# A change to a kernel

A Trainium2 kernel in raw Bass. Each change is traced through the code before it is run; then its result is given, and at the end why.

## The inputs

From the reference program:

~~~python
kernel_name = 'mk_flamingo_gated_d1_seqx_r8_158b79'
~~~

The reference program's inputs, by name, type and shape:

~~~text
x: float32 [4, 256, 256]
ctx_512: float32 [4, 256, 64]
g_xattn: float32 [1]
g_ffn: float32 [1]
L0_xattn_W_k: float32 [64, 64]
L0_xattn_b_k: float32 [64]
L0_xattn_ln_gamma: float32 [256]
L0_xattn_ln_beta: float32 [256]
L0_ffn_gate_weight: float32 [16, 256]
L0_ffn_e_score_correction_bias: float32 [16]
L0_ffn_gate_w: float32 [16, 128, 256]
L0_ffn_up_w: float32 [16, 128, 256]
L0_ffn_down_w: float32 [16, 256, 128]
L0_ffn_sh_gate_w: float32 [256, 256]
L0_ffn_sh_up_w: float32 [256, 256]
L0_ffn_sh_down_w: float32 [256, 256]
~~~

## The kernel

This version passes the check below.

~~~python
from contextlib import ExitStack
import concourse.bass as bass
from concourse import mybir
F32 = mybir.dt.float32
F32R = mybir.dt.float32r
ALU = mybir.AluOpType
ACT = mybir.ActivationFunctionType
AX = mybir.AxisListType
P = 128
B, S, D = 4, 256, 256
CD = 64
E, FE = 16, 128
FS = 256
GROUPS, TOPK_GROUPS, TOPK = 4, 2, 4
ROUTED_SCALE = 2.5
NT = B * S // P
HALF = 4
HTOK = HALF * P
C = D // P
NSH = FS // P
NF = NSH + E
WCOL = 2 * C * P + D
GU = 2 * C * P
SIM_SCALE = float(D) ** -0.5
LN_EPS, SIM_EPS = 1e-5, 1e-6
PEN = float(2.0 ** 127)
OUT_OF_GROUP = -PEN / 2
WEIGHTED_LAST = (NSH, NSH + 1)
V_GAMMA, V_BETA, V_BIAS, V_GATES = 0, S, 2 * S, 2 * S + E
VROW = 2 * S + E + 2
def build(nc, x, ctxw, vecs, route_w, w_packed, out):
    x_v = x.rearrange("(t p) d -> p t d", p=P)
    out_v = out.rearrange("(t p) d -> p t d", p=P)
    w_v = w_packed.rearrange("n p c -> p n c")
    weight_rows = nc.dram_tensor("weight_rows", (2 * E, HTOK), F32, kind="Internal").ap()
    with ExitStack() as ctx:
        def sb(name, shape, dt=F32):
            return ctx.enter_context(nc.sbuf_tensor(name, shape, dt))
        def sem(name):
            return ctx.enter_context(nc.semaphore(name))
        bank = [ctx.enter_context(nc.psum_tensor(f"bank{i}", [P, 512], F32)) for i in range(8)]
        gate_ps, up_ps = bank[0:2], bank[2:4]
        acc_ps = [bank[4:6], bank[6:8]]
        kv_ps, kvT_ps = bank[4], [bank[5], bank[6], bank[5], bank[5]]
        lnT_ps = [bank[0], bank[1], bank[6], bank[7]]
        qT_ps = [bank[2], bank[3], bank[6], bank[7]]
        sim_ps = [bank[0], bank[1], bank[6], bank[7]]
        hT_ps = [bank[2], bank[3], bank[6], bank[7]]
        logitT_ps, logit_ps = [bank[4], bank[6]], [bank[5], bank[7]]
        first_row_ps = bank[6]
        fin_ps = [bank[4], bank[5], bank[0], bank[1]]
        ident = sb("ident", [P, P])
        before = sb("before", [P, GROUPS, GROUPS])
        zeros = sb("zeros", [P, HTOK], F32R)
        half_neg = sb("half_neg", [P, 2])
        vec = sb("vec", [P, VROW])
        gamma, beta = vec[:, V_GAMMA:V_GAMMA + S], vec[:, V_BETA:V_BETA + S]
        gamma_scaled = sb("gamma_scaled", [P, S])
        gates = sb("gates", [P, 2])
        cw = sb("cw", [CD + 1, B * S + CD])
        gw = sb("gw", [P, C, E])
        gw_parts = sb("gw_parts", [P, C, 2 * E], F32R)
        kv = sb("kv", [P, NT, CD])
        kvT = sb("kvT", [CD, B * S])
        xs = sb("xs", [P, NT, D])
        ln = sb("ln", [P, NT, D])
        lnT = sb("lnT", [P, B, C, S])
        qT = sb("qT", [CD, B, S])
        centred = sb("centred", [P, NT, S])
        logit = sb("logit", [P, NT, S])
        prob = sb("prob", [P, NT, S])
        x1 = sb("x1", [P, NT, D])
        hid = ln
        hT_hi = sb("hT_hi", [P, 2, C, HTOK], F32R)
        hT_lo = sb("hT_lo", [P, 2, C, HTOK], F32R)
        stats = sb("stats", [P, 3, NT, 6])
        meanvar = sb("meanvar", [P, 3, NT, 2])
        var_eps = sb("var_eps", [P, 3, NT])
        rstd = sb("rstd", [P, 3, NT])
        shift = sb("shift", [P, HALF])
        neg_max = sb("neg_max", [P, NT])
        exp_sum = sb("exp_sum", [P, NT])
        exp_rec = sb("exp_rec", [P, NT])
        attn_scale = sb("attn_scale", [P, NT])
        logitT = sb("logitT", [2 * E, 2, HTOK])
        route_logit = sb("route_logit", [P, 2, HALF, E])
        inv_score = sb("inv_score", [P, 2, HALF, E])
        score = sb("score", [P, NT, E])
        choice = sb("choice", [P, HALF, E])
        pairs = sb("pairs", [P, HALF * GROUPS, 6])
        gscore = sb("gscore", [P, HALF, GROUPS])
        beats = sb("beats", [P, HALF, GROUPS * GROUPS])
        ties = sb("ties", [P, HALF, GROUPS * GROUPS])
        rank = sb("rank", [P, HALF * GROUPS])
        masked = sb("masked", [P, HALF, E])
        top8 = sb("top8", [P, HALF, 8])
        replaced = sb("replaced", [P, HALF, E])
        picked = sb("picked", [P, HALF, E])
        pick_w = sb("pick_w", [P, HALF, E])
        w_sum = sb("w_sum", [P, HALF])
        w_rec = sb("w_rec", [P, HALF])
        w_tok = sb("w_tok", [P, 2, E, HALF])
        w_blk = sb("w_blk", [P, 2, E * HALF])
        w_raw = sb("w_raw", [P, NF, WCOL])
        w_hi, w_lo = sb("w_hi", [P, 2, WCOL], F32R), sb("w_lo", [P, 2, WCOL], F32R)
        w_row = sb("w_row", [P, 2, HTOK])
        silu_g = sb("silu_g", [P, 2, HTOK])
        weighted = sb("weighted", [P, 2, HTOK])
        act_f = sb("act_f", [P, 2, HTOK])
        act_hi, act_lo = sb("act_hi", [P, 2, HTOK], F32R), sb("act_lo", [P, 2, HTOK], F32R)
        ffnT = sb("ffnT", [P, 2, C, HTOK])
        x_in = [sem(f"x_in{b}") for b in range(B)]
        ctxw_in, vec_in, gw_in = sem("ctxw_in"), sem("vec_in"), sem("gw_in")
        w_in = [sem(f"w_in{i}") for i in range(2)]
        row_in = [sem(f"row_in{i}") for i in range(2)]
        rows_out = [sem(f"rows_out{c}") for c in range(2)]
        out_done = sem("out_done")
        ident_ready, consts_ready = sem("ident_ready"), sem("consts_ready")
        gates_ready, zeros_ready, warm_done = sem("gates_ready"), sem("zeros_ready"), sem("warm_done")
        kv_done, kvT_done = sem("kv_done"), sem("kvT_done")
        kv_ready, kvT_ready = sem("kv_ready"), sem("kvT_ready")
        dve_order = sem("dve_order")
        var_ready, rstd_ready = sem("var_ready"), sem("rstd_ready")
        def per_batch(name):
            return [sem(f"{name}{b}") for b in range(B)]
        ln_ready, lnT_done, lnT_ready = per_batch("ln_ready"), per_batch("lnT_done"), per_batch("lnT_ready")
        qT_done, qT_ready = per_batch("qT_done"), per_batch("qT_ready")
        sim_done, sim_read = per_batch("sim_done"), per_batch("sim_read")
        logits_ready, scale_ready, x1_ready = per_batch("logits_ready"), per_batch("scale_ready"), per_batch("x1_ready")
        max_ready, exp_ready = per_batch("max_ready"), per_batch("exp_ready")
        hid_ready, hT_done = per_batch("hid_ready"), per_batch("hT_done")
        hThi_ready, hTlo_ready = per_batch("hThi_ready"), per_batch("hTlo_ready")
        scaled_ready, gamma_ready, shift_ready = sem("scaled_ready"), sem("gamma_ready"), sem("shift_ready")
        gwhi_ready, gwlo_ready = sem("gwhi_ready"), sem("gwlo_ready")
        logitT_done, logitT_ready = sem("logitT_done"), sem("logitT_ready")
        logit_done, route_logit_ready, score_ready = sem("logit_done"), sem("route_logit_ready"), sem("score_ready")
        weights_ready, blk_ready, first_row_done = sem("weights_ready"), sem("blk_ready"), sem("first_row_done")
        hi_gu, hi_d = sem("hi_gu"), sem("hi_d")
        lo_gu, lo_d = sem("lo_gu"), sem("lo_d")
        gate_done, up_done, down_done = sem("gate_done"), sem("up_done"), sem("down_done")
        silu_done, weighted_done = sem("silu_done"), sem("weighted_done")
        act_done, acthi_done, actlo_done = sem("act_done"), sem("acthi_done"), sem("actlo_done")
        ffn0_ready, ffn1_ready = sem("ffn0_ready"), sem("ffn1_ready")
        fin_done, res_ready = sem("fin_done"), sem("res_ready")
        block = ctx.enter_context(nc.Block())
        def tiles(b):
            return (2 * b, 2 * b + 1)
        def batch_cols(b):
            return slice(b % 2 * S, (b % 2 + 1) * S)
        def spans(first):
            return (slice(0, S), slice(S, HTOK)) if first == 2 * NF - 1 else (slice(0, HTOK),)
        def summed(b):
            return NF if b < 2 else 2 * NF + 1
        def each_step(eng, step, between):
            def straight(first, last):
                for k in range(first, last):
                    step(k, k % 2, k)
                    for piece in between.get(k, ()):
                        piece()
            def loop(first, last):
                with eng.Fori(first // 2, last // 2) as j:
                    for s in range(2):
                        step(2 * j + s, s, first)
            straight(0, NF + 2)
            loop(NF + 2, 2 * NF - 2)
            straight(2 * NF - 2, 2 * NF)
        @block.sync
        def _(sp):
            def load_slice(n, par):
                sp.dma_start(w_raw[:, bass.ds(n, 1), :], w_v[:, bass.ds(n, 1), :]).then_inc(w_in[par], 16)
            def load_row(row, par):
                sp.dma_start(w_row[:, par, :], weight_rows[bass.ds(row, 1), :].partition_broadcast(P)
                             .rearrange("p o t -> p (o t)")).then_inc(row_in[par], 16)
            def write_rows(h):
                sp.wait_ge(blk_ready, h + 1)
                rows = weight_rows[h * E:(h + 1) * E, :].rearrange("(c n) (t q k) -> c q (n t) k", c=2, q=4, k=32)
                for c in range(2):
                    sp.dma_start(rows[c], w_blk[:, h, 32 * c:32 * c + 32]).then_inc(rows_out[c], 16)
            for b in range(B):
                sp.dma_start(xs[:, 2 * b:2 * b + 2, :], x_v[:, 2 * b:2 * b + 2, :]).then_inc(x_in[b], 16)
            ahead = 8
            for n in range(ahead):
                if n >= 2:
                    sp.wait_ge(w_in[n % 2], 16 * (n // 2))
                load_slice(n, n % 2)
            write_rows(0)
            sp.wait_ge(rows_out[0], 16)
            load_row(1, 1)
            sp.wait_ge(rows_out[1], 16)
            with sp.Fori(ahead // 2, NF // 2) as j:
                for s in range(2):
                    sp.wait_ge(w_in[s], 16 * j)
                    load_slice(2 * j + s, s)
                    sp.wait_ge(act_done, 2 * j + (s + 1 - ahead + NSH))
                    load_row(2 * j + (s + 2 - ahead), s)
            with sp.Fori(NF // 2, NF // 2 + (E - 2 - (NF - ahead)) // 2) as j:
                for s in range(2):
                    sp.wait_ge(act_done, 2 * j + (s + 1 - ahead + NSH))
                    load_row(2 * j + (s + 2 - ahead), s)
            write_rows(1)
            for c in range(2):
                sp.wait_ge(rows_out[c], 32)
            with sp.Fori(E // 2, E) as j:
                for s in range(2):
                    sp.wait_ge(act_done, 2 * j + (s - 1 + 2 * NSH))
                    load_row(2 * j + s, s)
            for b in range(B):
                sp.wait_ge(res_ready, b + 1)
                sp.dma_start(out_v[:, 2 * b:2 * b + 2, :], x1[:, 2 * b:2 * b + 2, :]).then_inc(out_done, 16)
            sp.wait_ge(out_done, 16 * B)
        @block.gpsimd
        def _(pool):
            nc.gpsimd.memset(half_neg[:], -0.5).then_inc(consts_ready, 1)
            nc.gpsimd.memset(ident[:], 0.0).then_inc(ident_ready, 1)
            pool.wait_ge(ident_ready, 1)
            nc.gpsimd.affine_select(out=ident[:], in_=ident[:], compare_op=ALU.not_equal, fill=1.0,
                                    base=0, pattern=[[-1, P]], channel_multiplier=1).then_inc(ident_ready, 1)
            nc.gpsimd.memset(before[:], 0.0).then_inc(consts_ready, 1)
            pool.wait_ge(consts_ready, 2)
            for g in range(GROUPS):
                nc.gpsimd.memset(before[:, g, g:g + 1], 0.5 - TOPK_GROUPS).then_inc(consts_ready, 1)
                if g >= 1:
                    nc.gpsimd.memset(before[:, g, 0:g], 1.0).then_inc(consts_ready, 1)
            roots = [0]
            def root(layer, b):
                roots[0] += 1
                pool.wait_ge(var_ready, roots[0])
                t = slice(2 * b, 2 * b + 2)
                nc.gpsimd.tensor_tensor(rstd[:, layer, t], var_eps[:, layer, t], half_neg[:], ALU.pow)\
                  .then_inc(rstd_ready, 1)
            def low(k, n, par, cols, high, done):
                pool.wait_ge(high, k + 1)
                nc.gpsimd.tensor_tensor(w_lo[:, par, cols], w_raw[:, bass.ds(n, 1), cols].rearrange("p o c -> p (o c)"),
                                        w_hi[:, par, cols].bitcast(F32), ALU.subtract).then_inc(done, 1)
            def low_gu(k, n, par):
                low(k, n, par, slice(0, GU), hi_gu, lo_gu)
            def low_d(k, n, par):
                low(k, n, par, slice(GU, WCOL), hi_d, lo_d)
            def step(k, par, first):
                base = 0 if first + 2 < NF else NF
                if first + 2 < 2 * NF:
                    low_gu(k + 2, k + (2 - base), par)
                base = 0 if first + 1 < NF else NF
                if first + 1 < 2 * NF:
                    low_d(k + 1, k + (1 - base), 1 - par)
            for b in range(B):
                root(0, b)
            pool.wait_ge(gwhi_ready, 1)
            nc.gpsimd.tensor_tensor(gw_parts[:, :, E:2 * E], gw[:], gw_parts[:, :, 0:E].bitcast(F32), ALU.subtract)\
              .then_inc(gwlo_ready, 1)
            low_gu(0, 0, 0)
            root(1, 0)
            root(1, 1)
            pool.wait_ge(scaled_ready, 1)
            nc.gpsimd.tensor_tensor(x1[:, 3, :], prob[:, 3, :], xs[:, 3, :], ALU.add).then_inc(x1_ready[1], 1)
            root(2, 0)
            root(2, 1)
            pool.wait_ge(hid_ready[1], 2)
            low_d(0, 0, 0)
            low_gu(1, 1, 1)
            root(1, 2)
            each_step(pool, step, {2: [lambda: root(1, 3)], 8: [lambda: root(2, 2)], 10: [lambda: root(2, 3)]})
        @block.scalar
        def _(act):
            act.dma_start(cw[:], ctxw).then_inc(ctxw_in, 16)
            act.dma_start(vec[:], vecs.partition_broadcast(P).rearrange("p o v -> p (o v)")).then_inc(vec_in, 16)
            act.dma_start(gw[:], route_w.rearrange("(c p) e -> p c e", p=P)).then_inc(gw_in, 16)
            def high(n, par, cols, done):
                nc.scalar.copy(w_hi[:, par, cols], w_raw[:, bass.ds(n, 1), cols].rearrange("p o c -> p (o c)"))\
                  .then_inc(done, 1)
            def high_gu(k, n, par, landed, free=True):
                if landed is not None:
                    act.wait_ge(w_in[par], landed)
                if free:
                    act.wait_ge(up_done, k - 1)
                high(n, par, slice(0, GU), hi_gu)
            def high_d(k, n, par, free=True):
                if free:
                    act.wait_ge(down_done, k - 1)
                high(n, par, slice(GU, WCOL), hi_d)
            def kvT_copy(b):
                act.wait_ge(kvT_done, b + 1)
                nc.scalar.copy(kvT[:, b * S:(b + 1) * S], kvT_ps[b][0:CD, batch_cols(b)]).then_inc(kvT_ready, 1)
            def kv_copy(h):
                act.wait_ge(kv_done, h + 1)
                nc.scalar.copy(kv[:, HALF * h:HALF * h + HALF, :].rearrange("p t d -> p (t d)"),
                               kv_ps[:, 0:HALF * CD]).then_inc(kv_ready, 1)
            def ln_copy(b):
                act.wait_ge(lnT_done[b], 1)
                nc.scalar.copy(lnT[:, b, :, :].rearrange("p c t -> p (c t)"), lnT_ps[b][:, :])\
                  .then_inc(lnT_ready[b], 1)
            def q_copy(b):
                act.wait_ge(qT_done[b], 1)
                nc.scalar.copy(qT[:, b, :], qT_ps[b][0:CD, 0:S]).then_inc(qT_ready[b], 1)
            def softmax_exp(b):
                act.wait_ge(max_ready[b], 1)
                for t in tiles(b):
                    nc.scalar.activation(prob[:, t, :], logit[:, t, :], ACT.Exp, bias=neg_max[:, t:t + 1],
                                         accum_out=exp_sum[:, t:t + 1]).then_inc(exp_ready[b], 1)
            def hidden_high(b):
                act.wait_ge(hT_done[b], 1)
                nc.scalar.copy(hT_hi[:, b // 2, :, b % 2 * S:(b % 2 + 1) * S],
                               hT_ps[b][:, :].rearrange("p (c t) -> p c t", c=C)).then_inc(hThi_ready[b], 1)
            def logitT_copy(h):
                act.wait_ge(logitT_done, h + 1)
                nc.scalar.copy(logitT[:, h, :], logitT_ps[h][0:2 * E, :]).then_inc(logitT_ready, 1)
            def logit_exp(h):
                act.wait_ge(route_logit_ready, h + 1)
                nc.scalar.activation(inv_score[:, h, :, :], route_logit[:, h, :, :], ACT.Exp, scale=-1.0)\
                  .then_inc(score_ready, 1)
            def step(k, par, first):
                act.wait_ge(gate_done, k + 1)
                if first >= 2:
                    act.wait_ge(act_done, k - 1)
                nc.scalar.activation(silu_g[:, par, :], gate_ps[par][:, :], ACT.Silu).then_inc(silu_done, 1)
                if first in table_change:
                    table_change[first]()
                base = 0 if first + 2 < NF else NF
                if first + 2 < 2 * NF:
                    high_gu(k + 2, k + (2 - base), par, None if base else 8 * (k + (2 - par)) + 16)
                base = 0 if first + 1 < NF else NF
                if first + 1 < 2 * NF:
                    high_d(k + 1, k + (1 - base), 1 - par, first >= 1)
            def ffn_copy(b):
                act.wait_ge(down_done, summed(b))
                nc.scalar.copy(ffnT[:, b // 2, 0, batch_cols(b)], acc_ps[b // 2][0][:, batch_cols(b)])\
                  .then_inc(ffn0_ready, 1)
            table_change = {6: lambda: (softmax_exp(2), softmax_exp(3)), 15: lambda: logit_exp(1)}
            kv_copy(0)
            kvT_copy(0)
            kvT_copy(1)
            act.wait_ge(vec_in, 16)
            nc.scalar.activation(gates[:], vec[:, V_GATES:V_GATES + 2], ACT.Tanh).then_inc(gates_ready, 1)
            nc.scalar.activation(gamma_scaled[:], gamma, ACT.Copy, scale=SIM_SCALE).then_inc(gamma_ready, 1)
            act.wait_ge(gw_in, 16)
            nc.scalar.copy(gw_parts[:, :, 0:E], gw[:]).then_inc(gwhi_ready, 1)
            ln_copy(0)
            ln_copy(1)
            q_copy(0)
            high_gu(0, 0, 0, 16, False)
            kv_copy(1)
            q_copy(1)
            kvT_copy(2)
            act.wait_ge(shift_ready, 1)
            for t in range(HALF, NT):
                nc.scalar.activation(ln[:, t, :], xs[:, t, :], ACT.Identity, scale=rstd[:, 0, t:t + 1],
                                     bias=shift[:, t - HALF:t - HALF + 1]).then_inc(ln_ready[t // 2], 1)
            softmax_exp(0)
            kvT_copy(3)
            ln_copy(2)
            ln_copy(3)
            softmax_exp(1)
            q_copy(2)
            q_copy(3)
            act.wait_ge(scale_ready[1], 1)
            nc.scalar.activation(prob[:, 3, :], prob[:, 3, :], ACT.Copy, scale=attn_scale[:, 3:4])\
              .then_inc(scaled_ready, 1)
            high_d(0, 0, 0, False)
            high_gu(1, 1, 1, 16, False)
            hidden_high(0)
            hidden_high(1)
            logitT_copy(0)
            logit_exp(0)
            each_step(act, step, {
                12: [lambda: hidden_high(2), lambda: hidden_high(3)],
                13: [lambda: logitT_copy(1)],
                NF: [lambda: ffn_copy(0), lambda: ffn_copy(1)],
            })
            ffn_copy(2)
            ffn_copy(3)
        @block.vector
        def _(dve):
            order = [0]
            def mark(ins):
                order[0] += 1
                ins.then_inc(dve_order, 1)
                return order[0]
            def link(ins):
                dve.wait_ge(dve_order, mark(ins))
            def mean_var(layer, b, source, scale2, eps):
                marks = [mark(nc.vector.bn_stats(stats[:, layer, t, :], source(t))) for t in tiles(b)]
                for t, stats_done in zip(tiles(b), marks):
                    dve.wait_ge(dve_order, stats_done)
                    ins = nc.vector.bn_aggr(meanvar[:, layer, t, :], stats[:, layer, t, :])
                link(ins)
                ts = slice(2 * b, 2 * b + 2)
                nc.vector.tensor_scalar(var_eps[:, layer, ts], meanvar[:, layer, ts, 1], scale2, eps,
                                        ALU.mult, ALU.add).then_inc(var_ready, 1)
            def normalise(layer, b, n_root, source, dst, ready):
                dve.wait_ge(rstd_ready, n_root)
                for t in tiles(b):
                    nc.vector.tensor_scalar(dst[:, t, :], source[:, t, :], meanvar[:, layer, t, 0:1],
                                            rstd[:, layer, t:t + 1], ALU.subtract, ALU.mult).then_inc(ready[b], 1)
            def x_stats(b):
                dve.wait_ge(x_in[b], 16)
                mean_var(0, b, lambda t: xs[:, t, :], 1.0, LN_EPS)
            def sim_of(b, t):
                return sim_ps[b][:, (t % 2) * S:(t % 2 + 1) * S]
            def sim_stats(b):
                dve.wait_ge(sim_done[b], 1)
                mean_var(1, b, lambda t: sim_of(b, t), SIM_SCALE ** 2, SIM_EPS)
            def sim_centre(b):
                for t in tiles(b):
                    nc.vector.scalar_tensor_tensor(centred[:, t, :], sim_of(b, t), meanvar[:, 1, t, 0:1], gamma_scaled[:],
                                                   ALU.subtract, ALU.mult).then_inc(sim_read[b], 1)
            def sim_logits(b, n_root):
                dve.wait_ge(rstd_ready, n_root)
                dve.wait_ge(sim_read[b], 2)
                for t in tiles(b):
                    ins = nc.vector.scalar_tensor_tensor(logit[:, t, :], centred[:, t, :], rstd[:, 1, t:t + 1], beta,
                                                         ALU.mult, ALU.add)
                link(ins)
                ts = slice(2 * b, 2 * b + 2)
                nc.vector.tensor_reduce(neg_max[:, ts], logit[:, ts, :], AX.X, ALU.max, negate=True)\
                  .then_inc(max_ready[b], 1)
            def attention_scale(b):
                ts = slice(2 * b, 2 * b + 2)
                dve.wait_ge(exp_ready[b], 2)
                link(nc.vector.reciprocal(exp_rec[:, ts], exp_sum[:, ts]))
                nc.vector.tensor_scalar(attn_scale[:, ts], exp_rec[:, ts], gates[:, 0:1], None, ALU.mult)\
                  .then_inc(scale_ready[b], 1)
            def residual(b, ts=None):
                dve.wait_ge(scale_ready[b], 1)
                for t in ts or tiles(b):
                    nc.vector.scalar_tensor_tensor(x1[:, t, :], prob[:, t, :], attn_scale[:, t:t + 1], xs[:, t, :],
                                                   ALU.mult, ALU.add).then_inc(x1_ready[b], 1)
            def x1_stats(b):
                dve.wait_ge(x1_ready[b], 2)
                mean_var(2, b, lambda t: x1[:, t, :], 1.0, LN_EPS)
            def hidden_low(b):
                dve.wait_ge(hThi_ready[b], 1)
                cols = slice(b % 2 * S, (b % 2 + 1) * S)
                nc.vector.tensor_tensor(hT_lo[:, b // 2, :, cols], hT_ps[b][:, :].rearrange("p (c t) -> p c t", c=C),
                                        hT_hi[:, b // 2, :, cols].bitcast(F32), ALU.subtract)\
                  .then_inc(hTlo_ready[b], 1)
            def step(k, par, first):
                dve.wait_ge(silu_done, k + 1)
                gated = silu_g
                late = first in WEIGHTED_LAST
                if not late and not (first < NSH or NF <= first < NF + NSH):
                    routed = k + (1 - NSH if first < NF else 1 - 2 * NSH)
                    dve.wait_ge(row_in[par], 8 * (routed - (1 - par)))
                    nc.vector.tensor_tensor(weighted[:, par, :], silu_g[:, par, :], w_row[:, par, :], ALU.mult)\
                      .then_inc(weighted_done, 1)
                    dve.wait_ge(weighted_done, routed - len(WEIGHTED_LAST))
                    gated = weighted
                dve.wait_ge(up_done, k + 1)
                if first >= 2:
                    dve.wait_ge(actlo_done, k - 1)
                if first >= 2:
                    dve.wait_ge(down_done, k - 1)
                if not late:
                    for toks in spans(first):
                        nc.vector.tensor_tensor(act_hi[:, par, toks], up_ps[par][:, toks], gated[:, par, toks],
                                                ALU.mult).then_inc(acthi_done, 1)
                for toks in spans(first):
                    ins = nc.vector.tensor_tensor(act_f[:, par, toks], up_ps[par][:, toks], gated[:, par, toks],
                                                  ALU.mult)
                    if not late:
                        ins.then_inc(act_done, 1)
                if late:
                    link(ins)
                    if first == NSH:
                        dve.wait_ge(first_row_done, 1)
                        row = first_row_ps[:, :]
                    else:
                        dve.wait_ge(row_in[par], 16)
                        row = w_row[:, par, :]
                    ins = nc.vector.tensor_tensor(act_f[:, par, :], act_f[:, par, :], row, ALU.mult)
                    ins.then_inc(act_done, 1)
                    dve.wait_ge(act_done, k + 1)
                    nc.vector.tensor_copy(act_hi[:, par, :], act_f[:, par, :]).then_inc(acthi_done, 1)
                for s, toks in enumerate(spans(first)):
                    dve.wait_ge(acthi_done, k + (s + 1))
                    dve.wait_ge(act_done, k + (s + 1))
                    nc.vector.tensor_tensor(act_lo[:, par, toks], act_f[:, par, toks],
                                            act_hi[:, par, toks].bitcast(F32), ALU.subtract).then_inc(actlo_done, 1)
            member = choice[:].rearrange("p t (g m) -> p (t g) m", g=GROUPS)
            def add_logits(h):
                dve.wait_ge(logit_done, h + 1)
                both = logit_ps[h][:, 0:HALF * 2 * E].rearrange("p (t r e) -> p t e r", r=2, e=E)
                nc.vector.tensor_reduce(route_logit[:, h, :, :], both, AX.X, ALU.add).then_inc(route_logit_ready, 1)
            def score_groups(h):
                dve.wait_ge(score_ready, h + 1)
                bias = vec[:, V_BIAS:V_BIAS + E].unsqueeze(1).to_broadcast([P, HALF, E])
                link(nc.vector.tensor_scalar(inv_score[:, h], inv_score[:, h], 1.0, None, ALU.add))
                link(nc.vector.reciprocal(score[:, HALF * h:HALF * h + HALF, :], inv_score[:, h]))
                link(nc.vector.tensor_tensor(choice[:], score[:, HALF * h:HALF * h + HALF, :], bias, ALU.add))
                nc.vector.tensor_tensor(pairs[:, :, 0:3], member[:, :, 0:3], member[:, :, 1:4], ALU.add)
                nc.vector.tensor_tensor(pairs[:, :, 3:5], member[:, :, 0:2], member[:, :, 2:4], ALU.add)
                link(nc.vector.tensor_tensor(pairs[:, :, 5:6], member[:, :, 0:1], member[:, :, 3:4], ALU.add))
                link(nc.vector.tensor_reduce(gscore[:].rearrange("p t g -> p (t g)"), pairs[:], AX.X, ALU.max))
            def rank_groups():
                def grid(a):
                    return a.rearrange("p t (g h) -> p t g h", g=GROUPS)
                other = gscore[:].unsqueeze(2).to_broadcast([P, HALF, GROUPS, GROUPS])
                own = gscore[:].unsqueeze(3).to_broadcast([P, HALF, GROUPS, GROUPS])
                nc.vector.tensor_tensor(grid(beats[:]), other, own, ALU.is_gt)
                link(nc.vector.tensor_tensor(grid(ties[:]), other, own, ALU.is_equal))
                earlier = before[:].rearrange("p g h -> p (g h)").unsqueeze(1).to_broadcast([P, HALF, GROUPS * GROUPS])
                link(nc.vector.tensor_tensor(ties[:], ties[:], earlier, ALU.mult))
                link(nc.vector.tensor_tensor(beats[:], beats[:], ties[:], ALU.add))
                link(nc.vector.tensor_reduce(rank[:], beats[:].rearrange("p t (g h) -> p (t g) h", g=GROUPS),
                                             AX.X, ALU.add))
            def mask_groups():
                link(nc.vector.scalar_tensor_tensor(masked[:].rearrange("p t (g m) -> p (t g) m", g=GROUPS),
                                                    rank[:].unsqueeze(2).to_broadcast([P, HALF * GROUPS, E // GROUPS]),
                                                    -PEN, member, ALU.mult, ALU.min))
                for t in range(HALF):
                    ins = nc.vector.max(top8[:, t, :], masked[:, t, :])
                link(ins)
                link(nc.vector.memset(top8[:, :, TOPK:8], OUT_OF_GROUP))
                for t in range(HALF):
                    ins = nc.vector.match_replace(replaced[:, t, :], top8[:, t, :], masked[:, t, :], OUT_OF_GROUP)
                link(ins)
            def pick_experts(h):
                link(nc.vector.tensor_tensor(picked[:], masked[:], replaced[:], ALU.not_equal))
                link(nc.vector.tensor_tensor(pick_w[:], picked[:], score[:, HALF * h:HALF * h + HALF, :], ALU.mult))
                link(nc.vector.tensor_reduce(w_sum[:], pick_w[:], AX.X, ALU.add))
                link(nc.vector.tensor_scalar(w_sum[:], w_sum[:], 1.0 / ROUTED_SCALE, 1e-20 / ROUTED_SCALE,
                                             ALU.mult, ALU.add))
                link(nc.vector.reciprocal(w_rec[:], w_sum[:]))
                ins = nc.vector.tensor_tensor(w_tok[:, h, :, :].rearrange("p e t -> p t e"), pick_w[:],
                                              w_rec[:].unsqueeze(2).to_broadcast([P, HALF, E]), ALU.mult)
                ins.then_inc(weights_ready, 1)
                dve.wait_ge(weights_ready, h + 1)
                nc.vector.transpose(w_blk[:, h, :], w_tok[:, h, :, :].rearrange("p e t -> p (e t)"))\
                  .then_inc(blk_ready, 1)
            def ffn_copy(b):
                dve.wait_ge(down_done, summed(b))
                nc.vector.tensor_copy(ffnT[:, b // 2, 1, batch_cols(b)], acc_ps[b // 2][1][:, batch_cols(b)])\
                  .then_inc(ffn1_ready, 1)
            def result(b):
                dve.wait_ge(fin_done, b + 1)
                own = x1[:, 2 * b:2 * b + 2, :].rearrange("p t d -> p (t d)")
                nc.vector.scalar_tensor_tensor(own, fin_ps[b][:, :], gates[:, 1:2], own, ALU.mult, ALU.add)\
                  .then_inc(res_ready, 1)
            nc.vector.memset(zeros[:].bitcast(F32), 0.0).then_inc(zeros_ready, 1)
            x_stats(0)
            x_stats(1)
            normalise(0, 0, 1, xs, ln, ln_ready)
            normalise(0, 1, 2, xs, ln, ln_ready)
            x_stats(2)
            x_stats(3)
            dve.wait_ge(gamma_ready, 1)
            sim_stats(0)
            dve.wait_ge(rstd_ready, 4)
            nc.vector.scalar_tensor_tensor(shift[:], meanvar[:, 0, HALF:NT, 0], -1.0, rstd[:, 0, HALF:NT],
                                           ALU.mult, ALU.mult).then_inc(shift_ready, 1)
            sim_centre(0)
            sim_logits(0, 5)
            sim_stats(1)
            sim_centre(1)
            sim_logits(1, 6)
            dve.wait_ge(gates_ready, 1)
            attention_scale(0)
            residual(0)
            attention_scale(1)
            x1_stats(0)
            residual(1, (2,))
            x1_stats(1)
            normalise(2, 0, 7, x1, hid, hid_ready)
            normalise(2, 1, 8, x1, hid, hid_ready)
            hidden_low(0)
            hidden_low(1)
            sim_stats(2)
            sim_centre(2)
            dve.wait_ge(consts_ready, 2 + 2 * GROUPS - 1)
            add_logits(0)
            score_groups(0)
            each_step(dve, step, {
                0: [rank_groups, mask_groups],
                1: [lambda: pick_experts(0)],
                2: [lambda: sim_stats(3), lambda: sim_centre(3)],
                4: [lambda: sim_logits(2, 9)],
                5: [lambda: sim_logits(3, 10)],
                7: [lambda: attention_scale(2), lambda: residual(2)],
                8: [lambda: x1_stats(2)],
                9: [lambda: attention_scale(3), lambda: residual(3)],
                10: [lambda: x1_stats(3)],
                11: [lambda: normalise(2, 2, 11, x1, hid, hid_ready), lambda: normalise(2, 3, 12, x1, hid, hid_ready)],
                12: [lambda: hidden_low(2), lambda: hidden_low(3)],
                14: [lambda: add_logits(1)],
                15: [lambda: score_groups(1), rank_groups],
                16: [mask_groups],
                17: [lambda: pick_experts(1)],
                NF: [lambda: ffn_copy(0), lambda: ffn_copy(1)],
                NF + 1: [lambda: result(0), lambda: result(1)],
            })
            ffn_copy(2)
            ffn_copy(3)
            result(2)
            result(3)
        @block.tensor
        def _(pe):
            wk = cw[:, B * S:B * S + CD]
            def project(h):
                for t in range(HALF):
                    positions = slice((HALF * h + t) * P, (HALF * h + t + 1) * P)
                    last = nc.tensor.matmul(kv_ps[:, t * CD:(t + 1) * CD], cw[:, positions], wk,
                                            start=True, stop=True)
                last.then_inc(kv_done, 1)
            def project_transposed(b):
                nc.tensor.matmul(kvT_ps[b][0:CD, batch_cols(b)], wk, cw[:, b * S:(b + 1) * S], start=True, stop=True)\
                  .then_inc(kvT_done, 1)
            def transposes(b, dst, source, ready, done):
                for i, t in enumerate(tiles(b)):
                    pe.wait_ge(ready[b], i + 1)
                    for c in range(C):
                        last = nc.tensor.transpose(dst[b][:, c * S + i * P:c * S + (i + 1) * P],
                                                   source[:, t, c * P:(c + 1) * P], ident[:])
                last.then_inc(done[b], 1)
            def query(b):
                pe.wait_ge(lnT_ready[b], 1)
                pe.wait_ge(kv_ready, b // 2 + 1)
                for c in range(C):
                    last = nc.tensor.matmul(qT_ps[b][0:CD, 0:S], kv[:, 2 * b + c, :], lnT[:, b, c, :],
                                            start=(c == 0), stop=(c == C - 1))
                last.then_inc(qT_done[b], 1)
            def similarity(b):
                pe.wait_ge(qT_ready[b], 1)
                pe.wait_ge(kvT_ready, b + 1)
                for i in range(2):
                    last = nc.tensor.matmul(sim_ps[b][:, i * S:(i + 1) * S], qT[:, b, i * P:(i + 1) * P],
                                            kvT[:, b * S:(b + 1) * S], start=True, stop=True)
                last.then_inc(sim_done[b], 1)
            def hidden(b):
                pe.wait_ge(sim_read[b], 2)
                transposes(b, hT_ps, hid, hid_ready, hT_done)
            def route(h):
                for b in (2 * h, 2 * h + 1):
                    pe.wait_ge(hThi_ready[b], 1)
                pe.wait_ge(gwlo_ready, 1)
                pe.wait_ge(kv_ready, 2)
                pe.wait_ge(kvT_ready, B)
                if h == 1:
                    pe.wait_ge(hTlo_ready[2], 1)
                    pe.wait_ge(hTlo_ready[3], 1)
                moving = [(c, m) for m in (hT_hi, hT_lo) for c in range(C)]
                for i, (c, m) in enumerate(moving):
                    if i == C:
                        for b in (2 * h, 2 * h + 1):
                            pe.wait_ge(hTlo_ready[b], 1)
                    last = nc.tensor.matmul(logitT_ps[h][0:2 * E, :], gw_parts[:, c, :], m[:, h, c, :],
                                            start=(i == 0), stop=(i == len(moving) - 1))
                last.then_inc(logitT_done, 1)
            def route_back(h):
                pe.wait_ge(logitT_ready, h + 1)
                for t in range(HALF):
                    last = nc.tensor.transpose(logit_ps[h][:, t * 2 * E:(t + 1) * 2 * E],
                                               logitT[:, h, t * P:(t + 1) * P], ident[0:2 * E, 0:2 * E])
                last.then_inc(logit_done, 1)
            def first_row():
                pe.wait_ge(weights_ready, 1)
                pe.wait_ge(sim_read[2], 2)
                for t in range(HALF):
                    last = nc.tensor.transpose(first_row_ps[:, t * P:(t + 1) * P],
                                               w_tok[:, 0, 0, t:t + 1].to_broadcast([P, P]), ident[:])
                last.then_inc(first_row_done, 1)
            def product(k, dst, w0, moving, par, midway=None):
                parts = [(w_hi, c, m) for c in range(C) for m in moving[c]]
                parts += [(w_lo, c, moving[c][0]) for c in range(C)]
                for i, (w, c, m) in enumerate(parts):
                    if midway is not None and i == len(parts) // 2:
                        midway()
                    if w is w_lo:
                        pe.wait_ge(lo_gu, k + 1)
                    last = nc.tensor.matmul(dst, w[:, par, w0 + c * P:w0 + (c + 1) * P], m, start=i == 0,
                                            stop=i == len(parts) - 1, skip_group_check=True)
                return last
            def first_gate(b):
                pe.wait_ge(hi_gu, 1)
                pe.wait_ge(lo_gu, 1)
                pe.wait_ge(hThi_ready[b], 1)
                for i, (w, m) in enumerate(((w_hi, hT_hi), (w_lo, hT_hi), (w_hi, hT_lo))):
                    if m is hT_lo:
                        pe.wait_ge(hTlo_ready[b], 1)
                    for c in range(C):
                        last = nc.tensor.matmul(gate_ps[0][:, batch_cols(b)], w[:, 0, c * P:(c + 1) * P],
                                                m[:, 0, c, batch_cols(b)], start=i == c == 0,
                                                stop=i == 2 and c == C - 1, skip_group_check=True)
                return last
            def gate_up(k, par, half, first):
                pe.wait_ge(hi_gu, k + 1)
                moving = [(hT_hi[:, half, c, :], hT_lo[:, half, c, :]) for c in range(C)]
                if first >= 2:
                    pe.wait_ge(silu_done, k - 1)
                if first == 0:
                    first_gate(1).then_inc(gate_done, 1)
                    route_back(0)
                else:
                    midway = first_row if first == NSH + 1 else None
                    product(k, gate_ps[par][:, :], 0, moving, par, midway).then_inc(gate_done, 1)
                if first >= 2:
                    pe.wait_ge(act_done, k - 1)
                product(k, up_ps[par][:, :], C * P, moving, par).then_inc(up_done, 1)
            def down(k, par, half, start, token_spans=spans(0)):
                pe.wait_ge(hi_d, k + 1)
                pe.wait_ge(lo_d, k + 1)
                for s, toks in enumerate(token_spans):
                    pe.wait_ge(acthi_done, k + (s + 1))
                    for i, (w, m) in enumerate(((w_hi, act_hi), (w_lo, act_hi), (w_hi, act_lo))):
                        if m is act_lo:
                            pe.wait_ge(actlo_done, k + (s + 1))
                        for c in range(C):
                            cols = slice(GU + c * P, GU + (c + 1) * P)
                            last = nc.tensor.matmul(acc_ps[half][c][:, toks], w[:, par, cols], m[:, par, toks],
                                                    start=start and i == 0, stop=i == 2, skip_group_check=True)
                    last.then_inc(down_done, 1)
            def step(k, par, first):
                gate_up(k, par, int(first >= NF), first)
                if first == 1:
                    pe.wait_ge(score_ready, 1)
                if first == NF + 1:
                    pe.wait_ge(score_ready, 2)
                if first >= 1:
                    down(k - 1, 1 - par, int(first - 1 >= NF), first - 1 in (0, NF))
            def finish(b):
                copied = 2 if b < 2 else b + 1
                pe.wait_ge(ffn0_ready, copied)
                pe.wait_ge(ffn1_ready, copied)
                if b >= 2:
                    pe.wait_ge(silu_done, 2 * NF - 3 + b)
                for i in range(2):
                    for c in range(C):
                        tok = slice((b % 2 * 2 + i) * P, (b % 2 * 2 + i + 1) * P)
                        last = nc.tensor.transpose(fin_ps[b][:, i * D + c * P:i * D + (c + 1) * P],
                                                   ffnT[:, b // 2, c, tok], ident[:])
                last.then_inc(fin_done, 1)
            def keep_warm(n, spare):
                for i in range(n):
                    last = nc.tensor.matmul(spare[:, :], zeros[:, 0:P], zeros[:], start=True, stop=True)
                last.then_inc(warm_done, 1)
            pe.wait_ge(zeros_ready, 1)
            keep_warm(10, bank[7])
            pe.wait_ge(ctxw_in, 16)
            project(0)
            project_transposed(0)
            project_transposed(1)
            keep_warm(3, bank[7])
            pe.wait_ge(ident_ready, 2)
            transposes(0, lnT_ps, ln, ln_ready, lnT_done)
            transposes(1, lnT_ps, ln, ln_ready, lnT_done)
            keep_warm(2, bank[7])
            query(0)
            pe.wait_ge(kv_ready, 1)
            project(1)
            similarity(0)
            query(1)
            pe.wait_ge(kvT_ready, 2)
            project_transposed(2)
            similarity(1)
            keep_warm(4, bank[7])
            pe.wait_ge(kvT_ready, 3)
            project_transposed(3)
            for b in (2, 3):
                transposes(b, lnT_ps, ln, ln_ready, lnT_done)
            for b in (2, 3):
                query(b)
            for b in (2, 3):
                similarity(b)
            keep_warm(6, bank[5])
            hidden(0)
            hidden(1)
            first_gate(0)
            route(0)
            each_step(pe, step, {
                12: [lambda: hidden(2), lambda: hidden(3)],
                13: [lambda: route(1)],
                14: [lambda: route_back(1)],
                NF + 1: [lambda: finish(0), lambda: finish(1)],
            })
            down(2 * NF - 1, 1, 1, False, spans(2 * NF - 1))
            finish(2)
            finish(3)
def kernel(x, ctx_512, g_xattn, g_ffn, L0_xattn_W_k, L0_xattn_b_k, L0_xattn_ln_gamma, L0_xattn_ln_beta,
           L0_ffn_gate_weight, L0_ffn_e_score_correction_bias, L0_ffn_gate_w, L0_ffn_up_w, L0_ffn_down_w,
           L0_ffn_sh_gate_w, L0_ffn_sh_up_w, L0_ffn_sh_down_w):
    import numpy as np
    import concourse.bacc as bacc
    from concourse.bass_utils import run_bass_kernel_spmd as run
    def arr(a):
        return np.asarray(a)
    def slices(gate, up, down):
        n = gate.shape[0]
        parts = [w.transpose(0, 2, 1).reshape(n, C, P, P).transpose(0, 2, 1, 3).reshape(n, P, C * P)
                 for w in (gate, up)]
        return np.concatenate(parts + [down.transpose(0, 2, 1)], axis=2)
    tokens = B * S
    ctxT = arr(ctx_512).reshape(tokens, CD).T
    ones = np.ones((1, tokens), np.float32)
    wk = np.concatenate([arr(L0_xattn_W_k).T, arr(L0_xattn_b_k).reshape(1, CD)], axis=0)
    sh = slices(arr(L0_ffn_sh_gate_w).reshape(NSH, P, D), arr(L0_ffn_sh_up_w).reshape(NSH, P, D),
                arr(L0_ffn_sh_down_w).reshape(D, NSH, P).transpose(1, 0, 2))
    arrays = {
        "x_in": arr(x).reshape(tokens, D),
        "ctxw_in": np.concatenate([np.concatenate([ctxT, ones], axis=0), wk], axis=1),
        "vecs_in": np.concatenate([arr(a).reshape(-1) for a in (
            L0_xattn_ln_gamma, L0_xattn_ln_beta, L0_ffn_e_score_correction_bias, g_xattn, g_ffn)]).reshape(1, -1),
        "route_in": arr(L0_ffn_gate_weight).T,
        "w_in": np.concatenate([sh, slices(arr(L0_ffn_gate_w), arr(L0_ffn_up_w), arr(L0_ffn_down_w))], axis=0),
    }
    arrays = {k: np.ascontiguousarray(v) for k, v in arrays.items()}
    nc = bacc.Bacc("TRN2", target_bir_lowering=False, num_devices=1)
    args = [nc.dram_tensor(k, v.shape, F32, kind="ExternalInput").ap() for k, v in arrays.items()]
    out = nc.dram_tensor("out", (tokens, D), F32, kind="ExternalOutput").ap()
    build(nc, *args, out)
    r = run(nc, [arrays], core_ids=[0])
    return r.results[0]["out"].reshape(B, S, D)
~~~

## The check

Each version is built for the chip and then run in the instruction-level simulator with its race detector on. The run must end, and the outputs must be finite and agree with the reference within bounds. A version can fail by a data race, a semaphore race, a deadlock, NaN or inf, wrong values, a read of memory that it has not written, or a refusal by the build. The simulator fills memory that was never written with NaN and refuses most reads of bytes that still belong to an earlier tile. The race detector takes semaphore waits and drains, with what follows from them, as order. Queue order serves between TensorE's matmuls and transposes, except in the row-tile case below; on another engine it does not order a compute instruction's write after an earlier compute instruction's read, whatever the distance. It also counts as data races, when nothing orders them, two engines on one PSUM bank and 32-partition quadrant, reads included; two matmuls from different row tiles of one tiling mode into one bank and quadrant; and two Pool instructions in which different Q7 cores both read or both write the same 16 partitions, the cores being counted from each operand's start partition. A wait on an engine's compute instruction covers its earlier compute instructions. Most reads of SBUF or PSUM bytes last written under another tensor's name are refused, padding included.

## Change 1, to the kernel above

~~~diff
--- before.py
+++ after.py
@@ -104,9 +104,7 @@
         w_raw = sb("w_raw", [P, NF, WCOL])
         w_hi, w_lo = sb("w_hi", [P, 2, WCOL], F32R), sb("w_lo", [P, 2, WCOL], F32R)
         w_row = sb("w_row", [P, 2, HTOK])
-        silu_g = sb("silu_g", [P, 2, HTOK])
         weighted = sb("weighted", [P, 2, HTOK])
-        act_f = sb("act_f", [P, 2, HTOK])
         act_hi, act_lo = sb("act_hi", [P, 2, HTOK], F32R), sb("act_lo", [P, 2, HTOK], F32R)
         ffnT = sb("ffnT", [P, 2, C, HTOK])
         x_in = [sem(f"x_in{b}") for b in range(B)]
@@ -151,6 +149,8 @@
             return (slice(0, S), slice(S, HTOK)) if first == 2 * NF - 1 else (slice(0, HTOK),)
         def summed(b):
             return NF if b < 2 else 2 * NF + 1
+        def shared_or_late(first):
+            return first in WEIGHTED_LAST or first < NSH or NF <= first < NF + NSH
         def each_step(eng, step, between):
             def straight(first, last):
                 for k in range(first, last):
@@ -310,9 +310,10 @@
                   .then_inc(score_ready, 1)
             def step(k, par, first):
                 act.wait_ge(gate_done, k + 1)
-                if first >= 2:
+                routed = not shared_or_late(first)
+                if not routed and first >= 2:
                     act.wait_ge(act_done, k - 1)
-                nc.scalar.activation(silu_g[:, par, :], gate_ps[par][:, :], ACT.Silu).then_inc(silu_done, 1)
+                nc.scalar.activation(gate_ps[par][:, :] if routed else weighted[:, par, :], gate_ps[par][:, :], ACT.Silu).then_inc(silu_done, 1)
                 if first in table_change:
                     table_change[first]()
                 base = 0 if first + 2 < NF else NF
@@ -435,45 +436,36 @@
                   .then_inc(hTlo_ready[b], 1)
             def step(k, par, first):
                 dve.wait_ge(silu_done, k + 1)
-                gated = silu_g
                 late = first in WEIGHTED_LAST
-                if not late and not (first < NSH or NF <= first < NF + NSH):
+                if not shared_or_late(first):
                     routed = k + (1 - NSH if first < NF else 1 - 2 * NSH)
                     dve.wait_ge(row_in[par], 8 * (routed - (1 - par)))
-                    nc.vector.tensor_tensor(weighted[:, par, :], silu_g[:, par, :], w_row[:, par, :], ALU.mult)\
+                    nc.vector.tensor_tensor(weighted[:, par, :], gate_ps[par][:, :], w_row[:, par, :], ALU.mult)\
                       .then_inc(weighted_done, 1)
                     dve.wait_ge(weighted_done, routed - len(WEIGHTED_LAST))
-                    gated = weighted
                 dve.wait_ge(up_done, k + 1)
                 if first >= 2:
-                    dve.wait_ge(actlo_done, k - 1)
-                if first >= 2:
                     dve.wait_ge(down_done, k - 1)
-                if not late:
-                    for toks in spans(first):
-                        nc.vector.tensor_tensor(act_hi[:, par, toks], up_ps[par][:, toks], gated[:, par, toks],
-                                                ALU.mult).then_inc(acthi_done, 1)
-                for toks in spans(first):
-                    ins = nc.vector.tensor_tensor(act_f[:, par, toks], up_ps[par][:, toks], gated[:, par, toks],
-                                                  ALU.mult)
-                    if not late:
-                        ins.then_inc(act_done, 1)
                 if late:
-                    link(ins)
+                    link(nc.vector.tensor_tensor(weighted[:, par, :], up_ps[par][:, :], weighted[:, par, :], ALU.mult))
                     if first == NSH:
                         dve.wait_ge(first_row_done, 1)
                         row = first_row_ps[:, :]
                     else:
                         dve.wait_ge(row_in[par], 16)
                         row = w_row[:, par, :]
-                    ins = nc.vector.tensor_tensor(act_f[:, par, :], act_f[:, par, :], row, ALU.mult)
-                    ins.then_inc(act_done, 1)
-                    dve.wait_ge(act_done, k + 1)
-                    nc.vector.tensor_copy(act_hi[:, par, :], act_f[:, par, :]).then_inc(acthi_done, 1)
+                else:
+                    row = up_ps[par][:, :]
+                for toks in spans(first):
+                    nc.vector.tensor_tensor(act_hi[:, par, toks], row[:, toks], weighted[:, par, toks], ALU.mult)\
+                      .then_inc(acthi_done, 1)
+                for toks in spans(first):
+                    nc.vector.tensor_tensor(up_ps[par][:, toks], row[:, toks], weighted[:, par, toks], ALU.mult)\
+                      .then_inc(act_done, 1)
                 for s, toks in enumerate(spans(first)):
                     dve.wait_ge(acthi_done, k + (s + 1))
                     dve.wait_ge(act_done, k + (s + 1))
-                    nc.vector.tensor_tensor(act_lo[:, par, toks], act_f[:, par, toks],
+                    nc.vector.tensor_tensor(act_lo[:, par, toks], up_ps[par][:, toks],
                                             act_hi[:, par, toks].bitcast(F32), ALU.subtract).then_inc(actlo_done, 1)
             member = choice[:].rearrange("p t (g m) -> p (t g) m", g=GROUPS)
             def add_logits(h):
@@ -684,7 +676,7 @@
                 pe.wait_ge(hi_gu, k + 1)
                 moving = [(hT_hi[:, half, c, :], hT_lo[:, half, c, :]) for c in range(C)]
                 if first >= 2:
-                    pe.wait_ge(silu_done, k - 1)
+                    pe.wait_ge(act_done, k - 1)
                 if first == 0:
                     first_gate(1).then_inc(gate_done, 1)
                     route_back(0)
@@ -692,7 +684,7 @@
                     midway = first_row if first == NSH + 1 else None
                     product(k, gate_ps[par][:, :], 0, moving, par, midway).then_inc(gate_done, 1)
                 if first >= 2:
-                    pe.wait_ge(act_done, k - 1)
+                    pe.wait_ge(actlo_done, k - 1)
                 product(k, up_ps[par][:, :], C * P, moving, par).then_inc(up_done, 1)
             def down(k, par, half, start, token_spans=spans(0)):
                 pe.wait_ge(hi_d, k + 1)
@@ -720,7 +712,7 @@
                 pe.wait_ge(ffn0_ready, copied)
                 pe.wait_ge(ffn1_ready, copied)
                 if b >= 2:
-                    pe.wait_ge(silu_done, 2 * NF - 3 + b)
+                    pe.wait_ge(act_done, 2 * NF - 3 + b + b % 2)
                 for i in range(2):
                     for c in range(C):
                         tok = slice((b % 2 * 2 + i) * P, (b % 2 * 2 + i + 1) * P)
~~~

### Trace

1. Hunks in order.
- The `silu_g` and `act_f` allocations go (SBUF shrinks by 8 KiB per partition).
- A helper `shared_or_late(first)` is added: true for 0 to 3 and for 18, 19.
- ACT `step`: SiLU writes `gate_ps[par]` in place (bank 0 or 1) for routed steps, and `weighted[:, par, :]` otherwise. The `act_done` wait stays only for the non-routed steps.
- DVE `step`: `weighted` is computed from `gate_ps`. The wait `actlo_done, k - 1` goes. The late path works in place in `weighted`. The fp32 product goes into `up_ps[par]` (bank 2 or 3), and `act_lo` reads it there.
- PE `gate_up`: the gate wait moves from `silu_done` to `act_done`, the up wait from `act_done` to `actlo_done`.
- PE `finish`: for b >= 2 the wait becomes `act_done, 2 * NF - 3 + b + b % 2`.

2. Is the in-place SiLU ordered? At k=4, PE writes gate bank 0 after `act_done >= 3`, which means DVE step 2 is through its products. ACT waits `gate_done >= 5`, then reads and writes bank 0 in one instruction. DVE waits `silu_done >= 5` and reads `gate_ps[0]`. At k=6, PE waits `act_done >= 5`. That increment comes from step 4's product, later in DVE's queue than the `weighted` read, so the read is covered. A middle trip, k=20, has first=20, which is not in the helper's set; its gate product needs `act_done >= 19`, given by step 18. ACT, DVE and PE therefore take turns on banks 0 and 1.

3. Non-routed SiLU into `weighted[:, par, :]`: who used those bytes before? At k=0 and k=1 nobody did. At k=2, ACT waits `act_done >= 1`, so step 0's two products that read `weighted[:, 0]` are finished. At k=18 it waits for 17, which covers step 16. At k=4, DVE itself writes `weighted[:, 0]`; step 2 last read it in its act product, and step 2 then waited `act_done >= 3`. These all close through waits already passed.

4. Late steps, k=2 and k=3. `link(nc.vector.tensor_tensor(weighted[:, par, :], up_ps[par][:, :], weighted[:, par, :], ALU.mult))` reads `up_ps` and is waited on. Next, `act_hi` is row times `weighted`. Last, `up_ps` is written with row times `weighted`, the bank's only earlier DVE reader being the linked one. At k=2, `first_row_ps` is bank 6, guarded by `first_row_done`; at k=3 the row is `w_row[:, 1]`. The written values match the old ones: the product of up and SiLU, then the row. The order inside the late path is sound.

5. Are the operands legal? The Trainium skill's PSUM page allows VectorE one tensor input from PSUM. `gate_ps` pairs with `w_row`, `up_ps` with `weighted`, `first_row_ps` with `weighted`, and `up_ps` with `act_hi`: one PSUM input each. The writes into PSUM by ACT and DVE are fp32, a 4-byte dtype, which the same page permits. No refusal appears here.

6. Non-late steps: is the new write to `up_ps` ordered with the reads of it? Take k=0, spans of one piece, `row = up_ps[0][:, :]`. DVE issues:
   - `nc.vector.tensor_tensor(act_hi[:, par, toks], row[:, toks], weighted[:, par, toks], ALU.mult)`, which reads bank 2 and increments `acthi_done`;
   - `nc.vector.tensor_tensor(up_ps[par][:, toks], row[:, toks], weighted[:, par, toks], ALU.mult)`, which overwrites bank 2 and increments `act_done`.

   Between the two there is no wait. The waits on `acthi_done` and `act_done` stand only in the loop that follows, before `act_lo`. The second instruction writes the same 512 columns on 128 partitions that the first one reads. Before the change the second destination was `act_f`, which the first did not read, so no such pair existed.

7. Does something else order that pair? Both are on VectorE. The check says queue order on an engine other than TensorE does not order a write after an earlier read, whatever the distance. Other engines' waits cannot help, because the write does not wait on any of them after the read was issued: the last waits before it are `up_done` and, from k=2, `down_done`, and neither follows from `acthi_done` of this step. The Trainium skill's VectorE page speaks of a DRAIN between ops, but calls it no data-visibility fence, and the check counts only waits and explicit drains. So the write-after-read on `up_ps[par]` is unordered at k=0. The same happens at k=1, at every routed step, and at k=18 and 19. In step 35 with two spans, two `act_hi` reads precede two writes, again without a wait.

8. Remaining places: the removed `actlo_done, k - 1` wait. It kept `act_hi` and `act_f` at k from overwriting what `act_lo` of k-2 reads. Now PE waits `actlo_done >= k - 1` before the up product, and DVE waits `up_done >= k + 1`, so `act_hi` is covered. The up bank is also free: `act_lo` of k-2 is its last reader.

9. Cycle check. PE step 3 gate waits `act_done >= 2`, given by step 1; its midway `first_row` comes before DVE step 2 needs it. PE step 4 gate waits `act_done >= 3`, which needs step 2 and `first_row_done`, already issued. Step k-2 on DVE needs `down_done >= k - 3`, produced by `down(k-4)` in PE step k-3. No cycle shows.

10. `finish`: b=2 waits for 36-3+2+0 = 35, the count after step 34, the last user of bank 0. b=3 waits for 36-3+3+1 = 37; step 35 adds two increments, 35+2 = 37, so bank 1 is free. Both counts are reachable.

11. Weighing. The cross-engine hand-offs, the counts and the operands close. The one fault is in step 7: the DVE read of `up_ps[par]` for `act_hi` followed at once by a DVE write of the same bytes, with no wait between. It is present at the first step on every schedule. The forecast is that the race detector reports a data race on the up bank, before any question of values arises.

Verdict before the run: it fails with a data race (chance of passing: 5 in 100).

### Result

The version passed the check. It also gave the right result on a Trainium2 chip.

## Why change 1 passed

A near version was refused by the build:

~~~text
AssertionError: tensor_tensor: in0 and in1 cannot both be in PSUM; an instruction reads at most one non-scalar input from PSUM (copy one to SBUF first)
  line 565, in _: each_step(dve, step, {
  line 162, in each_step: straight(0, NF + 2)
  line 155, in straight: step(k, k % 2, k)
  line 448, in step: nc.vector.tensor_tensor(act_hi[:, par, toks], up_ps[par][:, toks], gated[:, toks],
~~~

From that version to this one:

~~~diff
--- before.py
+++ after.py
@@ -150,4 +150,6 @@
         def summed(b):
             return NF if b < 2 else 2 * NF + 1
+        def shared_or_late(first):
+            return first in WEIGHTED_LAST or first < NSH or NF <= first < NF + NSH
         def each_step(eng, step, between):
             def straight(first, last):
@@ -309,5 +311,8 @@
             def step(k, par, first):
                 act.wait_ge(gate_done, k + 1)
-                nc.scalar.activation(gate_ps[par][:, :], gate_ps[par][:, :], ACT.Silu).then_inc(silu_done, 1)
+                routed = not shared_or_late(first)
+                if not routed and first >= 2:
+                    act.wait_ge(act_done, k - 1)
+                nc.scalar.activation(gate_ps[par][:, :] if routed else weighted[:, par, :], gate_ps[par][:, :], ACT.Silu).then_inc(silu_done, 1)
                 if first in table_change:
                     table_change[first]()
@@ -432,27 +437,16 @@
             def step(k, par, first):
                 dve.wait_ge(silu_done, k + 1)
-                gated = gate_ps[par][:, :]
                 late = first in WEIGHTED_LAST
-                if not late and not (first < NSH or NF <= first < NF + NSH):
+                if not shared_or_late(first):
                     routed = k + (1 - NSH if first < NF else 1 - 2 * NSH)
                     dve.wait_ge(row_in[par], 8 * (routed - (1 - par)))
-                    nc.vector.tensor_tensor(weighted[:, par, :], gated, w_row[:, par, :], ALU.mult)\
+                    nc.vector.tensor_tensor(weighted[:, par, :], gate_ps[par][:, :], w_row[:, par, :], ALU.mult)\
                       .then_inc(weighted_done, 1)
                     dve.wait_ge(weighted_done, routed - len(WEIGHTED_LAST))
-                    gated = weighted[:, par, :]
                 dve.wait_ge(up_done, k + 1)
                 if first >= 2:
                     dve.wait_ge(down_done, k - 1)
-                if not late:
-                    for toks in spans(first):
-                        nc.vector.tensor_tensor(act_hi[:, par, toks], up_ps[par][:, toks], gated[:, toks],
-                                                ALU.mult).then_inc(acthi_done, 1)
-                for toks in spans(first):
-                    ins = nc.vector.tensor_tensor(up_ps[par][:, toks], up_ps[par][:, toks], gated[:, toks],
-                                                  ALU.mult)
-                    if not late:
-                        ins.then_inc(act_done, 1)
                 if late:
-                    link(ins)
+                    link(nc.vector.tensor_tensor(weighted[:, par, :], up_ps[par][:, :], weighted[:, par, :], ALU.mult))
                     if first == NSH:
                         dve.wait_ge(first_row_done, 1)
@@ -461,8 +455,12 @@
                         dve.wait_ge(row_in[par], 16)
                         row = w_row[:, par, :]
-                    ins = nc.vector.tensor_tensor(up_ps[par][:, :], up_ps[par][:, :], row, ALU.mult)
-                    ins.then_inc(act_done, 1)
-                    dve.wait_ge(act_done, k + 1)
-                    nc.vector.tensor_copy(act_hi[:, par, :], up_ps[par][:, :]).then_inc(acthi_done, 1)
+                else:
+                    row = up_ps[par][:, :]
+                for toks in spans(first):
+                    nc.vector.tensor_tensor(act_hi[:, par, toks], row[:, toks], weighted[:, par, toks], ALU.mult)\
+                      .then_inc(acthi_done, 1)
+                for toks in spans(first):
+                    nc.vector.tensor_tensor(up_ps[par][:, toks], row[:, toks], weighted[:, par, toks], ALU.mult)\
+                      .then_inc(act_done, 1)
                 for s, toks in enumerate(spans(first)):
                     dve.wait_ge(acthi_done, k + (s + 1))
~~~

The place the build could most easily have refused is the operand pair of each VectorE product. The PSUM skill page lets a VectorE instruction take at most one tensor input from PSUM, and the near version's message states the same rule.

That version kept SiLU in `gate_ps` and set `gated = gate_ps[par][:, :]`. At step 0, a shared expert, `act_hi` therefore multiplied `up_ps` by `gate_ps`, both in PSUM. The traceback stops there. Its late product at `first == NSH`, `up_ps` by `first_row_ps`, breaks the same rule in code the build did not reach.

Here ACT writes `weighted[:, par, :]` unless `routed`. Routed steps bring the value to SBUF through `gate_ps` times `w_row`. The late steps keep up times SiLU in `weighted`. Every later product then pairs `row` with SBUF.

The reuse of `weighted` is held by `act.wait_ge(act_done, k - 1)` where ACT writes it and by DVE's own earlier `act_done` waits where DVE writes it, the reuse of the banks by PE's `act_done` and `actlo_done` waits.

The in-place write to `up_ps` right after the `act_hi` read has no wait between. The run reported no race there and the chip result was right; why the detector accepts this pair is not shown by any printed line.

The trace in hindsight. Step 11 and the verdict went wrong. They took `up_ps[par][:, toks], row[:, toks], weighted[:, par, toks]` after the `act_hi` read as a certain race. Step 6 read the missing wait correctly, and the stated queue-order rule does point that way, but the run contradicts the conclusion; no printed line shows the exemption.

The VectorE page's DRAIN warning, which step 7 cited, does not decide this pair. That warning measures a read after a write, a stale value. Here a later write follows an earlier read, and both instructions read the same columns in the same order. The page does not settle that case, since it also says an instruction that is not held starts earlier.

Step 5 did check the rule behind the near version's refusal and closed it correctly. The counts recomputed in steps 2, 3, 8, 9 and 10 hold, among them 35 and 37 in `finish`.

To carry over. When SBUF scratch is folded into PSUM, list both inputs of every VectorE product on each branch, since only one may be in PSUM. Do not carry a measured read-after-write hazard over to a same-engine write after a read without separate evidence.
